# A change to a kernel

A Trainium2 kernel in raw Bass. Each change is traced through the code before it is run; then its result is given, and at the end why.

## The inputs

From the reference program:

~~~python
kernel_name = 'mk_sandwich_d1_jaxref_r4_64e541'
~~~

The reference program's inputs, by name, type and shape:

~~~text
L0_attn_x: float32 [2, 2048, 256]
L0_attn_Wq: float32 [256, 256]
L0_attn_Wk: float32 [256, 256]
L0_attn_Wv: float32 [256, 256]
L0_attn_Wo: float32 [256, 256]
L0_attn_q_norm_w: float32 [16]
L0_attn_k_norm_w: float32 [16]
L0_ffn_w1_w: float32 [1024, 256]
L0_ffn_w1_s: float32 [1024]
L0_ffn_w2_w: float32 [1024, 256]
L0_ffn_w2_s: float32 [1024]
L0_ffn_h1_w: float32 [1024, 1024]
L0_ffn_h1_s: float32 [1024]
L0_ffn_h2_w: float32 [1024, 1024]
L0_ffn_h2_s: float32 [1024]
L0_ffn_w3_w: float32 [256, 1024]
L0_ffn_w3_s: float32 [256]
~~~

## The kernel

This version passes the check below. Parts that the changes do not touch are left out, as marked.

~~~python
from contextlib import ExitStack
import numpy as np
import concourse.bass as bass
from concourse import mybir
F32 = mybir.dt.float32
F32R = mybir.dt.float32r
I32 = mybir.dt.int32
ALU = mybir.AluOpType
ACT = mybir.ActivationFunctionType
AX = mybir.AxisListType
P = 128
B, T, D = 2, 2048, 256
H, HD = 16, 16
# ... lines 14 to 17 left out
HC = HID // P
QH = 4
NU = B * H // QH
QW = 512
NQT = T // QW
# ... lines 23 to 27 left out
LN_EPS = 1e-5
RMS_EPS = 1e-6
MASKED = -1e30
TG = 4
NG = NT // TG
MAX_SCORE = 40.0
# ... lines 34 to 42 stand in the diff
    def __init__(self, nc, start):
        self.nc, self.at = nc, start
    def __call__(self, name, shape, dt=F32):
        t = self.nc.alloc_sbuf_tensor_at(name, shape, dt, offset=self.at)
        self.at += -(-4 * int(np.prod(shape[1:])) // 32) * 32
        return t
def at(it, per, n):
    return it * per + n
# ... lines 51 to 69 left out
def peeled(eng, n, body):
    body(0, True, False)
    with eng.Fori(1, n - 1) as it:
        body(it, False, False)
    body(n - 1, False, True)
# ... lines 75 to 100 left out
    out = []
    for k in range(2):
        for n, (items, _) in enumerate(banks):
            out += [(n, item) for item in items[k:k + 1]]
    return out
GROUPS = score_groups()
# ... lines 107 to 113 stand in the diff
FIRST = {}
for _i, (_qt, _banks, _) in enumerate(GROUPS):
    for _items, _ in _banks:
        FIRST.setdefault(_items[0][0] // KPQ, _i)
LAST = {qt: i for i, (qt, _, ends) in enumerate(GROUPS) if ends}
def build(nc, x, wq, wk, wv, wo, qw, kw, cos, sin, wffn, w1s, w2s, h1s, h2s, w3s, out):
    def dram(name, shape):
        return nc.dram_tensor(name, shape, F32, kind="Internal").ap()
    qk_parts = dram("qk_parts", [2, 2, B, H * HD, T])
    v_all = dram("v_all", [NU, P, TPB, QH * STRIP])
    neg_max = dram("neg_max", [B * H, T])
    attn_t = dram("attn_t", [B, H * HD, T])
    with ExitStack() as top:
# ... lines 127 to 129 left out
        g.kq_in = [top.enter_context(nc.semaphore(f"kq_in{i}")) for i in range(NQT)]
        g.wo_in = top.enter_context(nc.semaphore("wo_in"))
        g.v_in = [top.enter_context(nc.semaphore(f"v_in{i}")) for i in range(NQT)]
        g.psum = top.enter_context(nc.psum_tensor("psum", [P, 8 * QW], F32))
        g.bank = [g.psum[:, i * QW:(i + 1) * QW] for i in range(8)]
# ... lines 135 to 152 left out
        g.o_sb = [work(f"o_sb{i}", [P, QW]) for i in range(2)]
        g.den = work("den", [P, QW])
        g.o_norm = [work(f"o_norm{i}", [P, QW]) for i in range(2)]
        g.staged = work("staged", [P, W_CHUNK])
        probs_at = work.at
        g.probs = [work(f"probs{i}", [P, 2 * QW]) for i in range(NPB)]
        g.mid = Arena(nc, weights_at + H // QH * W_CHUNK * 4)
        after = Arena(nc, work_at)
        g.Wo = after("Wo", [P, DC, D])
        g.S = after("S_scales", [P, 4, HC])
# ... lines 163 to 170 left out
        g.rs = after("rs", [P, 3, TG])
        g.xs = after("xs", [P, 2, DC, QW], F32R)
        g.xfT = after("xfT", [P, DC, QW])
        first = prep(nc, g, Arena(nc, weights_at), g.mid, Arena(nc, work.at), Arena(nc, probs_at), x, wq, wk, wv,
                     qw, kw, cos, sin, qk_parts, v_all)
        heads = attention(nc, g, x, wo, wffn, w1s, w2s, h1s, h2s, w3s, qk_parts, v_all, attn_t, first)
# ... lines 177 to 183 stand in the diff
                first.gpsimd(pool)
                heads.gpsimd(pool)
            @block.scalar
            def _(act):
                heads.start_scalar(act)
                first.scalar(act)
                heads.scalar(act)
            @block.tensor
            def _(pe):
                first.tensor(pe)
                heads.tensor(pe)
            @block.vector
            def _(dve):
                first.vector(dve)
                heads.vector(dve)
        ffn(nc, g, after, Arena(nc, weights_at), wo, wffn, x, qk_parts, v_all, neg_max, attn_t, out)
def prep(nc, g, low, mid, high, probs_at, x, wq, wk, wv, qw, kw, cos, sin, qk_parts, v_all):
    ident, passed, bank = g.ident, g.passed, g.bank
# ... lines 202 to 209 left out
    mid.at = low.at
# ... lines 211 to 215 left out
    g.vst2 = mid("vst2", [P, 2, H // QH, QH * STRIP])
    vst = high("vst", [P, 2, H // QH, 2, QH * STRIP])
    C = high("C", [P, TPB, HD // 2])
    S = high("S", [P, TPB, HD // 2])
# ... lines 220 to 226 left out
    ms = high("ms", [P, 2, 2 * H])
    rms = high("rms", [P, 2, 2 * H])
    ri = high("ri", [P, 2, 2 * H])
# ... lines 230 to 237 left out
    p_tp = [bank[2 + i][:, 0:D].rearrange("p (c t) -> p c t", t=P) for i in range(2)]
    p_v = [bank[i][:, 0:D] for i in range(2)]
    p_qk = [bank[4 + i] for i in range(2)]
    p_tq = [bank[6 + i].rearrange("p (c t) -> p c t", t=P) for i in range(2)]
    x_in = [sem(f"x_in{i}") for i in range(NQT + 1)]
    w_in = sem("w_in")
# ... lines 244 to 258 left out
    v_ready = sem("v_ready")
# ... lines 260 to 267 left out
    lo_ready = sem("lo_ready")
    parts_out = [sem(f"parts_out{i}") for i in range(2)]
    v_out = [sem(f"v_out{i}") for i in range(2)]
    g.parts_out, g.v_out = parts_out, v_out
    NTILE = NQT * TG
    half = HD // 2
# ... lines 274 to 280 stand in the diff
        for j, w in enumerate((wq, wk, wv)):
            sp.dma_start(W[:, :, j * D:(j + 1) * D], w.rearrange("(c p) n -> p c n", p=P)).then_inc(w_in, 16)
        sp.dma_start(C[:], cos.rearrange("(t p) d -> p t d", p=P)).then_inc(tab_in, 16)
        sp.dma_start(S[:], sin.rearrange("(t p) d -> p t d", p=P)).then_inc(tab_in, 16)
        sp.dma_start(nw_raw[:, 0, :], qw.partition_broadcast(P)).then_inc(tab_in, 16)
        sp.dma_start(nw_raw[:, 1, :], kw.partition_broadcast(P)).then_inc(tab_in, 16)
        for it in range(1, NQT):
            load_x(it, piece_of(it))
        load_x(NQT, 2 * NQT - 1)
        def store(it, s):
# ... lines 291 to 293 left out
            sp.wait_ge(v_ready, at(it, TG, 2 * s + 2))
            sp.dma_start(v_all[0:H // QH].rearrange("u p k e -> p u k e")[:, :, keys:keys + 2],
                         vst[:, s]).then_inc(v_out[s], 16)
            for part, (buf, ready) in enumerate(((hi, hi_ready), (lo, lo_ready))):
# ... lines 298 to 303 left out
            sp.wait_ge(v_out[1], (it + 1) * 16)
            load_pair_piece(sp, qk_parts, g.QT, g.KT, 0, piece_of(it), g.kq_in[piece_of(it)])
            load_v_piece(sp, v_all, g.V, 0, piece_of(it), g.v_in[piece_of(it)])
        for it in range(NQT):
            store(it, 0)
# ... lines 309 to 314 stand in the diff
    def gpsimd(pool):
        pool.memset(ident[:], 0.0).then_inc(ident_ready, 1)
        pool.memset(g.eps[:, 0:1], LN_EPS).then_inc(eps_ready, 1)
        pool.memset(g.eps[:, 1:2], RMS_EPS).then_inc(eps_ready, 1)
        pool.memset(g.eps[:, 2:3], -0.5).then_inc(eps_ready, 1)
# ... lines 320 to 324 left out
        for n in range(NTILE):
# ... lines 326 to 331 left out
            pool.tensor_tensor(rd[:, s, :].rearrange("p (g d) -> p g d", d=HD),
                               rc[:, s, :].rearrange("p (g d) -> p g d", d=HD),
                               ri[:, s, :].unsqueeze(2).to_broadcast([P, 2 * H, HD]),
                               ALU.mult).then_inc(rd_ready, 1)
    def scalar(act):
# ... lines 337 to 339 left out
        def put_xn(n):
# ... lines 341 to 345 left out
        def put_xnT(n):
            s = n % 2
            act.wait_ge(xt_ready, n + 1)
            wait(act, qkv_ready, n - 1)
            nc.scalar.copy(xnT[:, s], p_tp[s]).then_inc(xnT_ready, 1)
# ... lines 351 to 358 left out
        put_xn(0)
        put_xn(1)
        put_xnT(0)
        group_std(1)
        for n in range(NTILE):
            s, it, j = n % 2, n // TG, n % TG
            if n + 2 < NTILE:
                put_xn(n + 2)
            if n + 1 < NTILE:
                put_xnT(n + 1)
# ... lines 369 to 372 left out
            nc.scalar.copy(vst[:, j // 2, :, s].rearrange("p u (h e) -> p u h e", e=STRIP)[:, :, :, 0:HD],
                           p_v[s].rearrange("p (u h e) -> p u h e", h=QH, e=HD)).then_inc(v_ready, 1)
# ... lines 375 to 384 left out
    def vector(dve):
# ... lines 386 to 426 left out
        def put_lo(n):
# ... lines 428 to 430 left out
            nc.vector.tensor_tensor(lo[:, h, :, s * P:(s + 1) * P], p_tq[s],
                                    hi[:, h, :, s * P:(s + 1) * P].bitcast(F32),
                                    ALU.subtract).then_inc(lo_ready, 1)
        for n in range(NTILE):
            s, it, j = n % 2, n // TG, n % TG
            if it < NQT - 1:
# ... lines 437 to 441 left out
                elif j == 2:
# ... lines 443 to 466 left out
    def turn_qk(pe, n):
        s = n % 2
        pe.wait_ge(rd_ready, n + 1)
        wait(pe, lo_ready, n - 1)
# ... lines 471 to 473 left out
    def tensor(pe):
        pe.wait_ge(ident_ready, 2)
        turn_x(pe, 0)
        pe.wait_ge(w_in, 48)
        for n in range(NTILE):
            s = n % 2
            if n + 1 < NTILE:
                turn_x(pe, n + 1)
            pe.wait_ge(xnT_ready, n + 1)
            wait(pe, rb_ready, n - 1)
            for c in range(DC):
                pe.matmul(p_qk[s], xnT[:, s, c, :], W[:, c, 0:2 * D], start=(c == 0), stop=(c == DC - 1))
            wait(pe, v_ready, n - 1)
            for c in range(DC):
                ins = pe.matmul(p_v[s], xnT[:, s, c, :], W[:, c, 2 * D:3 * D], start=(c == 0), stop=(c == DC - 1))
            ins.then_inc(qkv_ready, 1)
            if n >= 2:
                turn_qk(pe, n - 2)
    parts = Shared()
    parts.sync, parts.gpsimd, parts.scalar, parts.vector, parts.tensor = sync, gpsimd, scalar, vector, tensor
    parts.turn_qk, parts.n = turn_qk, NTILE
    parts.v_ready, parts.xnT_ready, parts.rb_ready, parts.sq_ready, parts.lo_ready = (
        v_ready, xnT_ready, rb_ready, sq_ready, lo_ready)
    return parts
def rotate(nc, qk, ra, rb, t1, t2):
    half = HD // 2
    qk4, ra4, rb4 = (t.rearrange("p (k h d) -> p k h d", k=2, d=HD) for t in (qk, ra, rb))
    nc.vector.tensor_tensor(ra4, qk4, t1.unsqueeze(2).to_broadcast([P, 2, H, HD]), ALU.mult)
    for a in range(2):
        ins = nc.vector.tensor_tensor(
            rb4[:, :, :, a * half:(a + 1) * half], qk4[:, :, :, (1 - a) * half:(2 - a) * half],
            t2[:, :, a * half:(a + 1) * half].unsqueeze(2).to_broadcast([P, 2, H, half]), ALU.mult)
# ... lines 506 to 509 left out
def prep_second(nc, g, s_, x, qk_parts, v_all, p_pp, bank_free):
# ... lines 511 to 524 left out
    ms = s_("ms2", [P, TG, 2 * H])
    rms = s_("rms2", [P, TG, 2 * H])
    ri = s_("ri2", [P, TG, 2 * H])
# ... lines 528 to 547 left out
    v_ready = sem("v_ready2")
# ... lines 549 to 553 left out
    lo_ready = sem("lo_ready2")
# ... lines 555 to 561 left out
    p.v_out, p.parts_out, p.lo_ready, p.ROUND = v_out, parts_out, lo_ready, ROUND
    p.lo_ready, p.tq_ready = lo_ready, tq_ready
# ... lines 564 to 567 left out
    def load_x(sp, u):
        wait_apart(sp, passed, xn_ready, at(u, TG, TG))
        sp.dma_start(x_t, xv[2 * NQT - 2 - u]).then_inc(x_in, 16)
    def store_v(sp, u, j):
        keys = (NQT - 1 - u) * KPQ + j
        wait_apart(sp, passed, v_ready, at(u, TG, j + 1))
        sp.dma_start(v_all[H // QH:NU].rearrange("u p k e -> p u k e")[:, :, bass.ds(keys, 1)],
                     vst[:, j % 2].unsqueeze(2)).then_inc(v_out[j % 2], 16)
    def store_parts(sp, u, j):
        tok = ((NQT - 1 - u) * KPQ + j) * P
        for part, (buf, ready) in enumerate(((hi, hi_ready), (lo, lo_ready))):
# ... lines 579 to 588 left out
    p.start_sync, p.load_x, p.store_v, p.store_parts, p.wait_parts, p.wait_v = (
        start_sync, load_x, store_v, store_parts, wait_parts, wait_v)
# ... lines 591 to 595 left out
    def put_xn(pool, u, j):
# ... lines 597 to 601 left out
    def put_rc(pool, u, j):
        wait_apart(pool, passed, rb_ready, at(u, TG, j + 1))
        pool.tensor_tensor(rc[:, j], ra[:], rb[:], ALU.add).then_inc(rc_ready, 1)
    def put_rd(pool, u, j):
# ... lines 606 to 608 left out
        pool.tensor_tensor(rd[:, j % 2].rearrange("p (g d) -> p g d", d=HD),
                           rc[:, j].rearrange("p (g d) -> p g d", d=HD),
                           ri[:, j].unsqueeze(2).to_broadcast([P, 2 * H, HD]), ALU.mult).then_inc(rd_ready, 1)
# ... lines 612 to 614 left out
    p.start_pool, p.put_xn, p.put_rc, p.put_rd, p.put_rstd = start_pool, put_xn, put_rc, put_rd, put_rstd
    def square(act, u, j):
        act.wait_ge(qk_made, at(u, TG, j + 1))
        act.wait_ge(ms_ready, at(u, TG, j + 1))
        nc.scalar.activation(sq[:], p_pp, ACT.Square).then_inc(sq_ready, 1)
# ... lines 620 to 623 left out
    p.square, p.root = square, root
# ... lines 625 to 628 left out
    def put_xnT(dve, u, j):
        wait_apart(dve, passed, xt_ready, at(u, TG, j + 3))
        nc.vector.tensor_copy(xnT[:], p_tp).then_inc(xnT_ready, 1)
# ... lines 632 to 638 left out
    def put_v(dve, u, j):
        wait_apart(dve, passed, v_made, at(u, TG, j + 1))
        wait_apart(dve, passed, v_out[j % 2], at(u, 32, 16 * (j // 2) + 16))
        nc.vector.tensor_copy(vst[:, j % 2].rearrange("p u (h e) -> p u h e", e=STRIP)[:, :, :, 0:HD],
                              p_v.rearrange("p (u h e) -> p u h e", h=QH, e=HD)).then_inc(v_ready, 1)
# ... lines 644 to 647 left out
    def split(dve, u, j):
        wait_apart(dve, passed, tq_ready, at(u, TG, j + 3))
        wait_apart(dve, passed, parts_out[j % 2], at(u, ROUND, 64 * (j // 2) + 64))
        nc.vector.tensor_copy(hi[:, j % 2], p_tq).then_inc(hi_ready, 1)
        wait_apart(dve, passed, hi_ready, at(u, TG, j + 1))
        nc.vector.tensor_tensor(lo[:, j % 2], p_tq, hi[:, j % 2].bitcast(F32), ALU.subtract).then_inc(lo_ready, 1)
    def next_stats(dve, u, part):
# ... lines 655 to 659 left out
        elif part == 2:
# ... lines 661 to 670 left out
    p.start_vector, p.put_xnT, p.turn, p.put_v, p.inverse, p.split, p.next_stats = (
        start_vector, put_xnT, turn, put_v, inverse, split, next_stats)
    def turn_x(pe, u, j, first):
        pe.wait_ge(xn_ready, at(u, TG, j + 1))
        if j:
            pe.wait_ge(v_ready, at(u, TG, j))
        elif first:
            bank_free(pe)
        else:
            pe.wait_ge(lo_ready, at(u, TG, 0))
# ... lines 681 to 688 left out
    def make_v(pe, u, j):
        pe.wait_ge(rb_ready, at(u, TG, j + 1))
        pe.wait_ge(sq_ready, at(u, TG, j + 1))
        for c in range(DC):
            ins = pe.matmul(p_v, xnT[:, c, :], W[:, c, 2 * D:3 * D], start=(c == 0), stop=(c == DC - 1))
        ins.then_inc(v_made, 1)
    def turn_qk(pe, u, j):
        pe.wait_ge(rd_ready, at(u, TG, j + 2))
        if j:
            pe.wait_ge(lo_ready, at(u, TG, j))
        else:
            pe.wait_ge(v_ready, at(u, TG, TG))
        for c in range(4):
            ins = pe.transpose(p_tq[:, c, :], rd[:, j % 2, c * P:(c + 1) * P], ident[:])
        ins.then_inc(tq_ready, 1)
    def tensor(pe, u, t, first):
        if t in X_AT:
# ... lines 706 to 713 stand in the diff
    return p
def load_quad_piece(sp, qk_parts, QT, KT, u, piece, landed):
    b, quad = u // (H // QH), u % (H // QH)
    for side, rows in ((0, (0, 0, 1, 1)), (1, (0, 1, 0, 1))):
        for r, part in enumerate(rows):
            src = qk_parts[part, side, b].rearrange("(q h d) t -> q d h t", h=QH, d=HD)[
# ... lines 720 to 722 left out
def load_pair_piece(sp, qk_parts, QT, KT, u, piece, landed):
    b, quad = u // (H // QH), u % (H // QH)
# ... lines 725 to 735 left out
def unbounded_attention(nc, g, s_, qk_parts, v_all, neg_max, attn_t):
# ... lines 737 to 741 left out
    V = s_("V_u", [P, TPB, QH, STRIP])
# ... lines 743 to 782 left out
    def sync(sp):
        with unbounded(sp):
            sp.nop().then_inc(fin_out, QH * 16)
            sp.dma_start(V[:], v_all.rearrange("u p k (h e) -> u p k h e", e=STRIP)[0]).then_inc(loaded, 16)
            for piece in range(NQT):
                load_quad_piece(sp, qk_parts, QS, KS, 0, piece, loaded)
            with sp.Fori(0, NU) as u:
                wait_apart(sp, passed, turned, u + 1)
                wait_apart(sp, passed, neg_ready, u + 1)
                sp.dma_start(neg_max.rearrange("(u h) (t p) -> u (h t) p", h=QH, p=P)[u],
                             neg[:].bitcast(F32)).then_inc(neg_out, 16)
                wait_apart(sp, passed, neg_out, at(u, 16, 16))
                for piece in range(NQT):
                    load_shift(sp, neg_max, QS, u, piece, shift_in)
                b, quad = u // (H // QH), u % (H // QH)
                for qt in range(NQT):
                    wait_apart(sp, passed, fin_ready, at(u, NQT, qt + 2))
                    for h in range(QH):
                        sp.dma_start(attn_t[b].rearrange("(q h d) t -> q h d t", h=QH, d=HD)[
                            quad, h, :, qt * QW:(qt + 1) * QW],
                            o_fin[h * STRIP:h * STRIP + HD, :]).then_inc(fin_out, 16)
                wait_apart(sp, passed, used, at(u, NI, NI))
                for piece in range(NQT):
                    load_quad_piece(sp, qk_parts, QS, KS, (u + 1) % NU, piece, loaded)
                sp.dma_start(V[:], v_all.rearrange("u p k (h e) -> u p k h e", e=STRIP)[(u + 1) % NU]).then_inc(loaded, 16)
            sp.wait_ge(fin_out, (NU * NQT + 1) * QH * 16)
            sp.wait_ge(loaded, (NU + 1) * NLOAD)
    def gpsimd(pool):
        with unbounded(pool):
# ... lines 812 to 817 left out
            with pool.Fori(0, NU) as u:
# ... lines 819 to 828 left out
    def scalar(act):
        with unbounded(act):
            with act.Fori(0, NU) as u:
# ... lines 832 to 835 left out
    def tensor(pe):
        with unbounded(pe):
            pe.wait_ge(consts_r, 2)
            pe.wait_ge(ones_ready, 1)
            with pe.Fori(0, NU) as u:
# ... lines 841 to 873 left out
    def vector(dve):
        with unbounded(dve):
# ... lines 876 to 881 left out
            with dve.Fori(0, NU) as u:
# ... lines 883 to 901 left out
    parts = Shared()
    parts.sync, parts.gpsimd, parts.scalar, parts.tensor, parts.vector = sync, gpsimd, scalar, tensor, vector
    return parts
def attention(nc, g, x, wo, wffn, w1s, w2s, h1s, h2s, w3s, qk_parts, v_all, attn_t, prepared):
    QT, KT, V, kq_in, v_in, passed, bank = g.QT, g.KT, g.V, g.kq_in, g.v_in, g.passed, g.bank
    ctx = g.ctx
    def sem(name):
# ... lines 909 to 915 stand in the diff
    probs_ready = sem("probs_ready")
    masked = sem("masked")
    probs_used = sem("probs_used")
    o_copied = sem("o_copied")
    den_ready = sem("den_ready")
# ... lines 921 to 924 left out
    def bank_free(pe):
        pe.wait_ge(prepared.lo_ready, prepared.n)
    second = prep_second(nc, g, g.mid, x, qk_parts, v_all, bank[7], bank_free)
    p_flag = bank[2][0:1, 0:1]
# ... lines 929 to 933 left out
        pe.wait_ge(worst_ready, 1)
        pe.wait_ge(ones_ready, 1)
        pe.matmul(p_flag, g.worst[:], g.ones[:], start=True, stop=True).then_inc(summed, 1)
    def put_flag(dve):
        dve.wait_ge(summed, 1)
# ... lines 939 to 951 stand in the diff
        def store_o(u, i, load):
            piece = NQT - 1 - i
            b, quad = u // (H // QH), u % (H // QH)
            wait_apart(sp, passed, o_ready, at(u, NQT, i + 1))
            if load:
                load_v_piece(sp, v_all, V, u + 1, piece, v_in[piece])
            for h in range(QH):
# ... lines 959 to 981 stand in the diff
            load_qk(u, 0)
            store_o(u, 2, True)
            store_o(u, 3, True)
        def body(u, last):
            n = u - H // QH
            for i, piece in enumerate(reversed(range(NQT))):
# ... lines 988 to 995 stand in the diff
        load_scales(sp, g, w1s, w2s, h1s, h2s, w3s, s_in)
        for s in range(2):
            sp.wait_ge(o_out[s], (NU * NQT // 2 + 1) * 64)
    def gpsimd(pool):
        second.start_pool(pool)
        def mask(buf, kinds):
            b0 = 0
            while b0 < len(kinds):
# ... lines 1004 to 1008 left out
                elif tri:
# ... lines 1010 to 1013 left out
                                                  pattern=[[0, v.shape[1]], [1, P]],
                                                  channel_multiplier=-1)
                b0 = m
            return ins
        def put_mask(u, i):
# ... lines 1019 to 1028 stand in the diff
                for put, j in BEHIND.get(i, []):
                    put(pool, u, j)
                if i == 57:
                    second.put_rstd(pool, u)
        with pool.Fori(H // QH, NU) as u:
            for i in MASKS:
                put_mask(u, i)
        pool.memset(g.ones[:], 1.0).then_inc(ones_ready, 1)
    def start_scalar(act):
        act.nop().then_inc(probs_ready, NSB)
    def scalar(act):
        nc.scalar.activation(g.warm[:], g.ident[:, 0:1], ACT.Exp)
        def body(u, more):
            for i, (qt, banks, ends) in enumerate(GROUPS):
                n = len(banks) * QW
                act.wait_ge(scores_ready, at(u, NGR, i + 1))
# ... lines 1045 to 1052 stand in the diff
            body(u, True)
        with act.Fori(H // QH, NU) as u:
            body(u, False)
        act.wait_ge(scores_ready, NU * NGR)
        for s in range(2):
            act.wait_ge(o_out[s], (NU // B * NQT // 2 + 1) * 64)
        load_wo(act, g, wo)
        first.load(act)
        first.scalar(act)
    def tensor(pe):
        pe.nop().then_inc(probs_used, NPB)
        def scores(u, i):
            qt, banks, _ = GROUPS[i]
            for piece in range(NQT):
                if i == FIRST[piece]:
                    pe.wait_ge(kq_in[piece], at(u, NDMA, NDMA))
            pe.wait_ge(probs_ready, at(u, NGR, i + 1))
            for n, (kb, h, q0, w, c) in in_turn(banks):
                rows = slice((h % 2) * PARTS, (h % 2 + 1) * PARTS)
                ins = pe.matmul(p_s[i % NSB][:, n * QW + c:n * QW + c + w],
                                KT[rows, h // 2, kb * P:(kb + 1) * P],
# ... lines 1074 to 1090 stand in the diff
                                    V[:, kb, h, :], probs[i % NPB][:, n * QW + c:n * QW + c + w],
# ... lines 1092 to 1111 stand in the diff
        pe.wait_ge(prepared.xnT_ready, prepared.n)
        scores(0, 1)
        prepared.turn_qk(pe, prepared.n - 1)
        pe.wait_ge(prepared.rb_ready, prepared.n)
        pe.wait_ge(prepared.sq_ready, prepared.n)
# ... lines 1117 to 1139 stand in the diff
            cols = slice(n * QW // 4, (n + m) * QW // 4)
            if n == 0:
                dve.wait_ge(den_ready, at(u, NQT, i + 1))
            nc.vector.reciprocal(den[:, cols], den[:, cols]).then_inc(rden_ready, m)
        def norm_o(u, i):
            dve.wait_ge(rden_ready, at(u, NQT * 4, 4 * i + 4))
            dve.wait_ge(o_out[i % 2], at(u, 128, 64 * (i // 2) + 64))
            nc.vector.tensor_tensor(o_norm[i % 2][:], o_sb[i % 2][:], den[:], ALU.mult).then_inc(o_ready, 1)
        def round_weights(chunk, quarter):
            cols = slice(quarter * QW, (quarter + 1) * QW)
            if quarter == 0:
                wait_apart(dve, passed, w_in, at(chunk, 16, 16))
            nc.vector.tensor_copy(g.Wr[:, chunk, cols], staged[:, cols]).then_inc(w_step, 1)
            wait_apart(dve, passed, w_step, at(chunk, WSTEPS, WSTEPS + 3 * quarter + 1))
            nc.vector.tensor_tensor(staged[:, cols], staged[:, cols], g.Wr[:, chunk, cols].bitcast(F32),
                                    ALU.subtract).then_inc(w_step, 1)
            wait_apart(dve, passed, w_step, at(chunk, WSTEPS, WSTEPS + 3 * quarter + 2))
            nc.vector.tensor_reduce(g.w_diff[:, bass.ds(chunk * 4 + quarter, 1)], staged[:, cols], AX.X, ALU.max,
                                    apply_absolute_value=True).then_inc(w_step, 1)
        for s in range(2):
            dve.wait_ge(g.parts_out[s], NQT * 64)
        with dve.Fori(0, H // QH) as u:
# ... lines 1162 to 1197 stand in the diff
            copy_o(u, 3)
            invert(u, 3, 0, 4)
            norm_o(u, 3)
        for s in range(2):
            dve.wait_ge(second.parts_out[s], NQT * second.ROUND + 64)
            dve.wait_ge(second.v_out[s], NQT * TG // 2 * 16 + 16)
# ... lines 1204 to 1215 stand in the diff
        dve.wait_ge(w_step, WSTEPS * (W_CHUNKS + 1))
# ... lines 1217 to 1223 stand in the diff
    eng.dma_start(g.at_in[:], attn_t[turn // (NG // B)].rearrange("(c p) t -> p c t", p=P)[
        :, :, bass.ds((turn % (NG // B)) * QW, QW)]).then_inc(landed, 16)
def load_x(eng, g, x, turn, landed):
    eng.dma_start(g.x_in[:], x.rearrange("(g t p) d -> g p t d", t=TG, p=P)[turn]).then_inc(landed, 16)
def project(pe, g, banks, y_made):
# ... lines 1229 to 1242 left out
def bank_tokens(bank):
    return bank.rearrange("p (j c t) -> p j c t", j=2, c=DC)
def split_xf(nc, dve, g, b, bank, ready, before):
    hi, lo = by_token(g.xs[:, 0], b), by_token(g.xs[:, 1], b)
    nc.vector.tensor_copy(hi, bank_tokens(bank)).then_inc(ready, 1)
    dve.wait_ge(ready, before + 1)
    nc.vector.tensor_tensor(lo, bank_tokens(bank), hi.bitcast(F32), ALU.subtract).then_inc(ready, 1)
# ... lines 1250 to 1271 left out
def mix_first(nc, g, x, attn_t, banks, tag, between_pe=None, between_dve=None):
# ... lines 1273 to 1277 left out
    split = sem("split")
# ... lines 1279 to 1283 left out
    def load(eng):
        load_at(eng, g, attn_t, 0, at_in)
        load_x(eng, g, x, 0, x_in)
# ... lines 1287 to 1289 left out
    def tensor(pe):
        pe.wait_ge(g.wo_in, 16)
        pe.wait_ge(at_in, 16)
        project(pe, g, banks, y_made)
        if between_pe:
            between_pe(pe)
        pe.wait_ge(step_m, MIX_STEPS)
        turn_xf(pe, g, banks, xt_ready)
# ... lines 1298 to 1301 left out
    def vector(dve):
# ... lines 1303 to 1321 left out
        for b in range(2):
            dve.wait_ge(xt_ready, b + 1)
            split_xf(nc, dve, g, b, banks[b], split, 2 * b)
        dve.wait_ge(split, 4)
    parts = Shared()
    parts.tensor, parts.scalar, parts.vector, parts.load, parts.wait_loads_used = (
        tensor, scalar, vector, load, wait_loads_used)
    return parts
def ffn(nc, g, s_, low, wo, wffn, x, qk_parts, v_all, neg_max, attn_t, out):
    passed, S, S3, xfT, xs, x2 = g.passed, g.S, g.S3, g.xfT, g.xs, g.x2
    if True:
# ... lines 1333 to 1344 left out
        NBK = 6
# ... lines 1346 to 1348 left out
        bank = g.bank[:NBK]
        p_mix = g.bank[NBK:]
        unbounded = unbounded_attention(nc, g, low, qk_parts, v_all, neg_max, attn_t)
        again = mix_first(nc, g, x, attn_t, p_mix, "_again")
        w_in = sem("w_in")
# ... lines 1354 to 1391 left out
        with nc.Block() as block:
            @block.sync
            def _(sp):
# ... lines 1395 to 1397 left out
                def body(it, first, last):
                    if not last:
                        wait_apart(sp, passed, y_made, at(it, TG, TG))
                        load_at(sp, g, attn_t, (it + 2) % NG, at_in)
                    if not first:
                        wait_apart(sp, passed, ob_ready, it)
                        store(it - 1)
                    if not last:
                        wait_apart(sp, passed, step_m, at(it, MIX_STEPS, MIX_X2))
                        load_x(sp, g, x, (it + 2) % NG, x_in)
                def program(exact):
                    if not exact:
                        for i in range(W_CHUNKS):
                            sp.dma_start(g.Wf[:, i, :], wffn[i]).then_inc(w_in, 16)
                        sp.wait_ge(w_in, W_CHUNKS * 16)
                    load_at(sp, g, attn_t, 1, at_in)
                    load_x(sp, g, x, 1, x_in)
                    peeled(sp, NG, body)
# ... lines 1416 to 1425 left out
            def _(pe):
                def wait_read(it, n):
# ... lines 1428 to 1430 left out
                    elif n >= 2 * HC:
                        pe.wait_ge(h23_ready, at(it, 2 * HC, 2 * HC + 2 * HC * turn + n - 2 * HC + 1))
                    elif n % 2:
# ... lines 1434 to 1436 left out
                def program(exact):
                    W1, W2, W3, H1, H2 = weights(g.Wr if exact else g.Wf)
                    order = [(p, c) for p in range(2) for c in range(HC - 1)] + [(0, HC - 1), (1, HC - 1)]
                    if not exact:
                        pe.wait_ge(w_in, W_CHUNKS * 16)
                    def body(it, first, last):
                        n = 0
                        def use(width, steps, *more):
                            nonlocal n
                            products = (steps,) + more
                            cuts = [range(len(steps) - 2), range(len(steps) - 2, len(steps))] if more else [range(len(steps))]
                            for ks in cuts:
                                for u, product in enumerate(products):
                                    if ks.start == 0:
                                        wait_read(it, n + u - NBK)
                                    for k in ks:
# ... lines 1453 to 1455 left out
                                        ins = pe.matmul(bank[(n + u) % NBK][:, 0:width], w, m, start=(k == 0),
                                                        stop=(k == len(product) - 1))
                                    if ks.stop == len(product):
# ... lines 1459 to 1468 left out
                        if not last:
                            pe.wait_ge(at_in, at(it, 16, 16))
                            project(pe, g, p_mix, y_made)
                        for layer, (W, src_s, src) in enumerate(((H1, ha_s, ha), (H2, hb_s, hb))):
                            if layer == 1 and not last:
# ... lines 1474 to 1478 left out
                            for m in range(HC):
                                col = slice(m * P, (m + 1) * P)
                                if exact:
                                    use(QW, [(W[:, c, col], src_s[:, p, c, :],
                                              2 * (layer * HC + c) + p if m == 0 else None) for p, c in order])
# ... lines 1484 to 1488 left out
                        if exact:
                            use(D, *[[(ha_s[:, p, c, toks[j]], W3[:, c, :], 2 * (2 * HC + c) + p if j == 0 else None)
                                      for p, c in order] for j in range(TG)])
# ... lines 1492 to 1494 left out
                    peeled(pe, NG, body)
                by_inputs(pe, program, unbounded.tensor, again.tensor)
            @block.scalar
            def _(act):
# ... lines 1499 to 1502 left out
                def program(exact):
                    def body(it, first, last):
                        for m in range(HC):
                            n = 2 * m
                            act.wait_ge(pe_ready, at(it, USES, n + 1))
                            act.wait_ge(h1_ready, at(it, HC, m + 1))
                            nc.scalar.activation(gate[m % 2][:], bank[n % NBK][:], ACT.Silu,
                                                 scale=S[:, 0, m:m + 1]).then_inc(gate_ready, 1)
                        if not first:
                            tail(it - 1)
                        if not last:
                            for k in range(2):
                                act.wait_ge(var_m, at(it, 2, k + 1))
                                nc.scalar.activation(g.sd[:, k], g.mv[:, k, :, 1], ACT.Sqrt).then_inc(std_m, 1)
                        for layer, whole_out in ((2, hb), (3, ha)):
                            for m in range(HC):
                                n = layer * HC + m
                                k = (layer - 1) * HC + m
                                act.wait_ge(pe_ready, at(it, USES, n + 1))
                                if exact:
                                    act.wait_ge(parts_ready, at(it, NPARTS, 2 * k + 2))
                                dst = temp[k % N_TEMP][:] if exact else whole_out[:, m, :]
                                nc.scalar.activation(dst, bank[n % NBK][:], ACT.Gelu,
                                                     scale=S[:, layer, m:m + 1]).then_inc(h23_ready, 1)
                    peeled(act, NG, body)
# ... lines 1528 to 1530 left out
            def _(dve):
# ... lines 1532 to 1534 left out
                def split(it, k, dst, m):
                    t = temp[k % N_TEMP]
                    nc.vector.tensor_copy(dst[:, 0, m], t[:]).then_inc(parts_ready, 1)
                    dve.wait_ge(parts_ready, at(it, NPARTS, 2 * N_TEMP + 2 * k + 1))
                    nc.vector.tensor_tensor(dst[:, 1, m], t[:], dst[:, 0, m].bitcast(F32),
                                            ALU.subtract).then_inc(parts_ready, 1)
# ... lines 1541 to 1557 left out
                def program(exact):
# ... lines 1559 to 1563 left out
                    def body(it, first, last):
                        for m in range(HC):
# ... lines 1566 to 1571 left out
                            nc.vector.scalar_tensor_tensor(out=dst, in0=bank[n % NBK][:], scalar=S[:, 1, m:m + 1],
                                                           in1=gate[m % 2][:], op0=ALU.mult,
                                                           op1=ALU.mult).then_inc(h1_ready, 1)
                            if exact:
                                dve.wait_ge(h1_ready, at(it, HC, 2 + m + 1))
                                split(it, m, ha_s, m)
                        if not first:
                            step_t = tail_start(it - 1)
                        if not last:
# ... lines 1581 to 1584 left out
                        if not first:
                            tail_end(it - 1, step_t)
                        if not last:
# ... lines 1588 to 1597 left out
                        for layer, dst in ((2, hb_s), (3, ha_s)):
                            if exact:
                                for m in range(HC):
                                    dve.wait_ge(h23_ready, at(it, 2 * HC, 2 * HC + (layer - 2) * HC + m + 1))
                                    split(it, (layer - 1) * HC + m, dst, m)
                            if layer == 2 and not last:
# ... lines 1604 to 1610 left out
                        for j in range(TG):
                            n = 4 * HC + j
                            dve.wait_ge(pe_ready, at(it, USES, n + 1))
                            nc.vector.tensor_tensor(y[:, j], bank[n % NBK][:, 0:D], S3[:], ALU.mult).then_inc(y_ready, 1)
                    peeled(dve, NG, body)
                    tail_end(NG - 1, tail_start(NG - 1))
                by_inputs(dve, program, unbounded.vector, again.vector)
def kernel(L0_attn_x, L0_attn_Wq, L0_attn_Wk, L0_attn_Wv, L0_attn_Wo, L0_attn_q_norm_w, L0_attn_k_norm_w,
# ... lines 1619 to 1630 left out
    arrays = {
# ... lines 1632 to 1635 left out
        "wffn": np.ascontiguousarray(np.concatenate(
# ... lines 1637 to 1647 left out
~~~

## The check

Each version is built for the chip and then run in the instruction-level simulator with its race detector on. The run must end, and the outputs must be finite and agree with the reference within bounds. A version can fail by a data race, a semaphore race, a deadlock, NaN or inf, wrong values, a read of memory that it has not written, or a refusal by the build. The simulator fills memory that was never written with NaN and refuses most reads of bytes that still belong to an earlier tile.

## Change 1, to the kernel above

~~~diff
--- before.py
+++ after.py
@@ -34,9 +34,11 @@
 W_CHUNK = 2048
 W_CHUNKS = (2 * D * HID + 2 * HID * HID + HID * D) // P // W_CHUNK
 WSTEPS = 12
-X_AT = (4, 8, 12, 16)
-TQ_AT = (23, 26, 29, 32)
-ROOT_AT = 44
+CYCLE = 4
+X_AT = (1, 4, 7, 10)
+TQ_AT = (14, 15, 16, 17)
+SPLIT_AT = (0, 13)
+ROOT_AT = 51
 class Shared:
     pass
 class Arena:
@@ -107,7 +109,7 @@
 NGR = len(GROUPS)
 NPB = 9
 NSB = 3
-LAG = 4
+LAG = 2
 assert NGR % NPB == 0 and NGR % NSB == 0
 HAS_TRI = [any(tri for _, tri in banks) for _, banks, _ in GROUPS]
 NMASK = sum(HAS_TRI)
@@ -177,7 +179,7 @@
         with nc.Block() as block:
             @block.sync
             def _(sp):
-                first.sync(sp)
+                first.sync(sp, lambda: heads.load_chunk(sp, 0))
                 heads.sync(sp)
             @block.gpsimd
             def _(pool):
@@ -274,7 +276,7 @@
     def piece_of(it):
         return NQT - 1 - it
     xv = x.rearrange("(n j p) d -> n p j d", j=TG, p=P)
-    def sync(sp):
+    def sync(sp, between):
         def load_x(n, group):
             sp.dma_start(X[:, n * TG:(n + 1) * TG, :], xv[group]).then_inc(x_in[n], 16)
         load_x(0, piece_of(0))
@@ -309,6 +311,8 @@
             if it:
                 load(it - 1)
             store(it, 1)
+            if it == 1:
+                between()
         sp.wait_ge(parts_out[0], NQT * 64)
         sp.wait_ge(v_out[0], NQT * 16)
         load(NQT - 1)
@@ -706,8 +710,8 @@
             turn_x(pe, u, X_AT.index(t), first)
         if t - 1 in X_AT:
             make_qk(pe, u, X_AT.index(t - 1))
-        if t - 3 in X_AT:
-            make_v(pe, u, X_AT.index(t - 3))
+        if t - 2 in X_AT:
+            make_v(pe, u, X_AT.index(t - 2))
         if t in TQ_AT:
             turn_qk(pe, u, TQ_AT.index(t))
     p.tensor = tensor
@@ -909,7 +913,8 @@
         return ctx.enter_context(nc.semaphore(name))
     o_sb, den, o_norm, staged, probs = g.o_sb, g.den, g.o_norm, g.staged, g.probs
     p_s = [g.psum[:, 2 * QW * i:2 * QW * (i + 1)] for i in range(NSB)]
-    p_o = bank[6]
+    def outputs(rich, order):
+        return bank[7 - order % 2] if rich else bank[6]
     w_in = sem("w_staged")
     w_step = sem("w_step")
     scores_ready = sem("scores_ready")
@@ -939,13 +944,15 @@
         nc.vector.scalar_tensor_tensor(out=g.fine[0:1, :], in0=p_flag, scalar=0.0, in1=g.qk_small_f[0:1, :],
                                        op0=ALU.is_le, op1=ALU.mult)
     first = mix_first(nc, g, x, attn_t, [bank[0], bank[1]], "_m", sum_flags, put_flag)
+    def load_chunk(sp, chunk):
+        sp.dma_start(staged[:], wffn[chunk]).then_inc(w_in, 16)
     def sync(sp):
         for s in range(2):
             sp.nop().then_inc(o_out[s], 64)
         second.start_sync(sp)
         def load_weights(chunk):
             wait_apart(sp, passed, w_step, at(chunk, WSTEPS, WSTEPS))
-            sp.dma_start(staged[:], wffn[chunk]).then_inc(w_in, 16)
+            load_chunk(sp, chunk)
         def load_qk(u, piece):
             wait_apart(sp, passed, scores_ready, at(u, NGR, LAST[piece] + 1))
             load_pair_piece(sp, qk_parts, QT, KT, u + 1, piece, kq_in[piece])
@@ -959,23 +966,22 @@
                 sp.dma_start(attn_t[b].rearrange("(q h d) t -> q h d t", h=QH, d=HD)[
                     quad, h, :, piece * QW:(piece + 1) * QW],
                     o_norm[i % 2][h * STRIP:h * STRIP + HD, :]).then_inc(o_out[i % 2], 16)
-        load_weights(0)
         with sp.Fori(0, H // QH) as u:
             second.store_v(sp, u, 0)
             second.store_v(sp, u, 1)
             second.wait_parts(sp, u)
             load_qk(u, 3)
+            second.load_x(sp, u)
             second.store_v(sp, u, 2)
-            second.load_x(sp, u)
             second.store_v(sp, u, 3)
             second.wait_v(sp, u + 1)
             store_o(u, 0, True)
             load_weights(u + 1)
+            load_qk(u, 2)
             second.store_parts(sp, u, 0)
-            load_qk(u, 2)
+            store_o(u, 1, True)
             second.store_parts(sp, u, 1)
             second.store_parts(sp, u, 2)
-            store_o(u, 1, True)
             load_qk(u, 1)
             second.store_parts(sp, u, 3)
             second.wait_parts(sp, u + 1)
@@ -988,8 +994,8 @@
                 if not last:
                     load_qk(u, piece)
                 store_o(u, i, not last)
-                if i % 2 == 0 and not last:
-                    load_weights(H // QH + 1 + 2 * n + i // 2)
+                if i < 2 and not last:
+                    load_weights(H // QH + 1 + 2 * n + i)
         with sp.Fori(H // QH, NU - 1) as u:
             body(u, False)
         body(NU - 1, True)
@@ -1019,10 +1025,10 @@
             wait_apart(pool, passed, probs_ready, at(u, NGR, i + 1 + NSB))
             mask(probs[i % NPB], [tuple(tri) for _, tri in GROUPS[i][1]]).then_inc(masked, 1)
         MASKS = [i for i in range(NGR) if HAS_TRI[i]]
-        BEHIND = {2: [(second.put_xn, 0)], 5: [(second.put_xn, 1), (second.put_rc, 0), (second.put_xn, 2),
-                                               (second.put_rc, 1), (second.put_xn, 3), (second.put_rc, 2)],
-                  35: [(second.put_rc, 3), (second.put_rd, 0), (second.put_rd, 1), (second.put_rd, 2)],
-                  57: [(second.put_rd, 3)]}
+        BEHIND = {2: [(second.put_xn, 0)],
+                  5: [(second.put_xn, 1), (second.put_rc, 0), (second.put_xn, 2), (second.put_rc, 1), (second.put_xn, 3)],
+                  35: [(second.put_rc, 2), (second.put_rc, 3)], 55: [(second.put_rd, 0)],
+                  57: [(second.put_rd, 1), (second.put_rd, 2), (second.put_rd, 3)]}
         with pool.Fori(0, H // QH) as u:
             for i in MASKS:
                 put_mask(u, i)
@@ -1045,8 +1051,8 @@
                 act.wait_ge(probs_used, at(u, NGR, i + 1))
                 nc.scalar.activation(probs[i % NPB][:, 0:n], p_s[i % NSB][:, 0:n],
                                      ACT.Exp).then_inc(probs_ready, 1)
-                if more and i - 6 in [2 * t for t in X_AT]:
-                    second.square(act, u, X_AT.index((i - 6) // 2))
+                if more and i % CYCLE == 0 and i // CYCLE - 2 in X_AT:
+                    second.square(act, u, X_AT.index(i // CYCLE - 2))
                 if more and i == ROOT_AT:
                     second.root(act, u)
         with act.Fori(0, H // QH) as u:
@@ -1074,17 +1080,18 @@
                                 QT[rows, h // 2, qt * QW + q0:qt * QW + q0 + w],
                                 start=True, stop=True)
             ins.then_inc(scores_ready, 1)
-        def values(u, i):
+        def values(u, i, rich):
             qt, banks, ends = GROUPS[i]
             order = NQT - 1 - qt
             if i == 0 or GROUPS[i - 1][0] != qt:
-                pe.wait_ge(o_copied, at(u, NQT, order + 1))
+                pe.wait_ge(o_copied, at(u, NQT, order + (0 if rich else 1)))
             if qt == NQT - 1:
                 piece = min(kb for items, _ in banks for kb, *_ in items) // KPQ
                 pe.wait_ge(v_in[piece], at(u, 16, 16))
             pe.wait_ge(probs_ready, at(u, NGR, i + 1 + NSB))
             if HAS_TRI[i]:
                 pe.wait_ge(masked, at(u, NMASK, sum(HAS_TRI[:i + 1])))
+            p_o = outputs(rich, order)
             for n, (items, _) in enumerate(banks):
                 for kb, h, q0, w, c in items:
                     ins = pe.matmul(p_o[h * STRIP:(h + 1) * STRIP, q0:q0 + w],
@@ -1092,21 +1099,30 @@
                                     start=(kb == KPQ * qt), stop=(kb == (0 if qt else 3)),
                                     skip_group_check=True)
             ins.then_inc(probs_used, 1)
-        def body(u, first, last, more):
-            for i in range(0, NGR, 2):
-                for k in range(i, i + 2):
-                    if k + NSB < NGR:
-                        scores(u, k + NSB)
+        def body(u, first, last, more, was_more):
+            def scores_of(*ks):
+                for k in ks:
+                    if k < NGR:
+                        scores(u, k)
                     elif not last:
-                        scores(u + 1, k + NSB - NGR)
+                        scores(u + 1, k - NGR)
+            def values_of(*ks):
+                for k in ks:
+                    if k >= 0:
+                        values(u, k, not more)
+                    elif not first:
+                        values(u - 1, NGR + k, not was_more)
+            for m in range(NGR // CYCLE):
+                i = m * CYCLE
+                scores_of(i + NSB, i + NSB + 1)
+                if more and m in SPLIT_AT:
+                    values_of(i - LAG, i - LAG + 1)
                 if more:
-                    second.tensor(pe, u, i // 2, first)
-                for k in range(i, i + 2):
-                    if k >= LAG:
-                        values(u, k - LAG)
-                    elif not first:
-                        values(u - 1, NGR + k - LAG)
-        pe.wait_ge(prepared.v_ready, prepared.n)
+                    second.tensor(pe, u, m, first)
+                scores_of(i + NSB + 2, i + NSB + 3)
+                if not (more and m in SPLIT_AT):
+                    values_of(i - LAG, i - LAG + 1)
+                values_of(i - LAG + 2, i - LAG + 3)
         scores(0, 0)
         prepared.turn_qk(pe, prepared.n - 2)
         pe.wait_ge(prepared.xnT_ready, prepared.n)
@@ -1117,23 +1133,25 @@
         scores(0, 2)
         assert NSB == 3
         pe.wait_ge(prepared.lo_ready, prepared.n)
-        body(0, True, False, True)
+        body(0, True, False, True, True)
         with pe.Fori(1, H // QH) as u:
-            body(u, False, False, True)
-        with pe.Fori(H // QH, NU - 1) as u:
-            body(u, False, False, False)
-        body(NU - 1, False, True, False)
+            body(u, False, False, True, True)
+        pe.wait_ge(second.lo_ready, NQT * TG)
+        body(H // QH, False, False, False, True)
+        with pe.Fori(H // QH + 1, NU - 1) as u:
+            body(u, False, False, False, False)
+        body(NU - 1, False, True, False, False)
         for i in range(LAG):
-            values(NU - 1, NGR - LAG + i)
+            values(NU - 1, NGR - LAG + i, True)
         pe.wait_ge(probs_ready, NU * NGR + NSB)
         first.tensor(pe)
     def vector(dve):
         dve.nop().then_inc(o_copied, 1)
         dve.nop().then_inc(w_step, WSTEPS)
         second.start_vector(dve)
-        def copy_o(u, i):
+        def copy_o(u, i, rich=False):
             dve.wait_ge(probs_used, at(u, NGR, LAST[NQT - 1 - i] + 1 + NPB))
-            nc.vector.tensor_copy(o_sb[i % 2][:], p_o).then_inc(o_copied, 1)
+            nc.vector.tensor_copy(o_sb[i % 2][:], outputs(rich, i)).then_inc(o_copied, 1)
             wait_apart(dve, passed, o_copied, at(u, NQT, i + 1 + 1))
             nc.vector.stream_shuffle(den[:], o_sb[i % 2][:], [HD] * STRIP).then_inc(den_ready, 1)
         def invert(u, i, n, m):
@@ -1162,36 +1180,36 @@
             round_weights(u, 0)
             second.put_xnT(dve, u, 0)
             second.turn(dve, u, 0)
+            second.put_v(dve, u, 0)
             round_weights(u, 1)
-            second.put_v(dve, u, 0)
             second.put_xnT(dve, u, 1)
             second.turn(dve, u, 1)
+            second.put_v(dve, u, 1)
             round_weights(u, 2)
-            second.put_v(dve, u, 1)
             second.put_xnT(dve, u, 2)
+            copy_o(u, 0)
             second.turn(dve, u, 2)
+            invert(u, 0, 0, 2)
+            second.put_v(dve, u, 2)
+            invert(u, 0, 2, 2)
+            norm_o(u, 0)
+            second.put_xnT(dve, u, 3)
             round_weights(u, 3)
-            second.put_v(dve, u, 2)
-            second.put_xnT(dve, u, 3)
-            copy_o(u, 0)
             second.turn(dve, u, 3)
-            invert(u, 0, 0, 1)
             second.put_v(dve, u, 3)
-            invert(u, 0, 1, 3)
-            norm_o(u, 0)
             second.inverse(dve, u)
+            copy_o(u, 1)
+            invert(u, 1, 0, 2)
+            second.split(dve, u, 0)
+            invert(u, 1, 2, 2)
+            norm_o(u, 1)
+            second.split(dve, u, 1)
             second.next_stats(dve, u, 0)
-            second.split(dve, u, 0)
+            second.split(dve, u, 2)
+            copy_o(u, 2)
             second.next_stats(dve, u, 1)
             second.next_stats(dve, u, 2)
-            second.split(dve, u, 1)
-            copy_o(u, 1)
-            invert(u, 1, 0, 2)
-            second.split(dve, u, 2)
-            invert(u, 1, 2, 2)
-            norm_o(u, 1)
             second.split(dve, u, 3)
-            copy_o(u, 2)
             invert(u, 2, 0, 4)
             norm_o(u, 2)
             second.next_stats(dve, u, 3)
@@ -1204,12 +1222,12 @@
         def body(u, last):
             n = u - H // QH
             for i in range(NQT):
-                copy_o(u, i)
+                copy_o(u, i, True)
                 invert(u, i, 0, 4)
                 norm_o(u, i)
-                if i == 0 or i == 2 and not last:
+                if i == 0 or i == 1 and not last:
                     for quarter in range(4):
-                        round_weights(H // QH + 2 * n + i // 2, quarter)
+                        round_weights(H // QH + 2 * n + i, quarter)
         with dve.Fori(H // QH, NU - 1) as u:
             body(u, False)
         body(NU - 1, True)
@@ -1217,7 +1235,7 @@
         nc.vector.tensor_reduce(g.worst[:], g.w_diff[:], AX.X, ALU.max).then_inc(worst_ready, 1)
         first.vector(dve)
     parts = Shared()
-    parts.start_scalar = start_scalar
+    parts.start_scalar, parts.load_chunk = start_scalar, load_chunk
     parts.sync, parts.gpsimd, parts.scalar, parts.tensor, parts.vector = sync, gpsimd, scalar, tensor, vector
     return parts
 def load_at(eng, g, attn_t, turn, landed):
~~~

### Trace

1. Hunks in order.
   - Constants: `CYCLE = 4`, new `X_AT`, `TQ_AT`, `SPLIT_AT`, `ROOT_AT`, and `LAG = 2`.
   - `first.sync(sp, lambda: ...)`: the load of weight chunk 0 moves into `prep`'s sync, buffer `staged`, semaphore `w_in`.
   - `make_v` comes two steps after `turn_x` instead of three (bank 7).
   - `outputs(rich, order)`: banks 7 and 6 in turn when rich, otherwise bank 6.
   - SP order of loads and stores, and chunk numbering `+ i` for i < 2.
   - Pool `BEHIND` table; ACT `square` placement.
   - PE `values` with `rich`, a new o_copied count, and a body in cycles of four. The line `pe.wait_ge(prepared.v_ready, prepared.n)` is removed before `scores(0, 0)`. A wait on `second.lo_ready` is added.
   - DVE: `copy_o` with `rich`, a reordered unit, and weight rounding for i = 0, 1.

2. Group count. NGR is a multiple of 9, and diagonal masks occur at 2, 5, 35 and 57. Per query tile the four heads need 6 diagonal groups plus 8 per earlier piece: 30 + 22 + 14 + 6 = 72. 72 // 4 = 18 cycles, m = 0..17, so `TQ_AT` ending at 17 fits. The listing of `score_groups` is partly left out, but the constants agree with 72.

3. Does the shorter lag block the PE? In cycle i it issues scores i+3 and i+4. scores(i+4) waits for probs_ready i+5, and the starting 3 makes that exp(i+1), whose scores were issued a cycle earlier. `values(i-2)` waits for exp(i-2). exp(k) needs probs_used k+1 with 9 given at the start, hence values(k-9). At i = 28 the last values issued are 28 and 29, which lets `copy_o(u, 0)` run; values(30) in m = 8 needs that copy. Nothing circular.

4. Does the bank 7 chain block? `turn_x(0)` is at m=1, `make_qk` at m=2 and `make_v` at m=3. The latter waits for sq_ready from `square`, after exp at i = 12. That needs scores 12, and PE has issued up to scores 16 before `second.tensor` at m=3. `turn_x(1)` at m=4 waits for v_ready 1, issued behind `make_v(0)`. For m=14, `turn_qk(0)` needs `put_rd` after mask 55, which needs exp 55; scores reach 60 by then. The root after exp 51 precedes it. `turn_qk(3)` at m=17 needs `split(2)`, behind `next_stats(0)` and its x load, which SP now issues earlier. Closed.

5. Are banks 6 and 7 reused too early when rich? Let g = 4u + order. `o_copied` starts at 1, so copy g-2 brings it to g. The rich wait is for g, so the previous user of the same bank is copied. At u=4, order 0 (g=16) takes bank 7, and `pe.wait_ge(second.lo_ready, NQT * TG)` waits for 16, the last reader of the prep bank. Order 1 (g=17, bank 6) waits for 17, which is copy 15, the last copy from bank 6 in u=3. The tail values of u=3 pass `not was_more` = False, bank 6, matching DVE's default `rich=False`. Closed.

6. Chunk 0 of `staged`: who reads it first? DVE rounds under w_in 16, and SP's next load waits for w_step. Chunks in the second half are 5 + 2n + i for loads and 4 + 2n + i for rounding. For n=0, the unit in the first loop loads up to chunk 4, and rounding i=0 uses 4, i=1 uses 5, loaded after i=0. The last body rounds only i=0, chunk 10, loaded at n=2, i=1. Consistent. `staged` sits below `probs_at`; whether a prep buffer in use overlaps it depends on arena lines left out.

7. What did the removed wait protect? In prep, `p_v = [bank[i][:, 0:D] for i in range(2)]` is banks 0 and 1. ACT reads them with `nc.scalar.copy(vst..., p_v[s]...).then_inc(v_ready, 1)`. `scores(0, 0)` writes bank 0 of `p_s[0]`, which is `g.psum[:, 0:2*QW]`: banks 0 and 1. The neighbouring waits divide the work: `xnT_ready` n guards banks 2 and 3 before `scores(0, 1)`, and `rb_ready` and `sq_ready` n guard banks 4 and 5 before `scores(0, 2)`. The v_ready wait guarded banks 0 and 1.

8. Does another wait replace it? NTILE = 16. In the last prep trip, n=15, PE does `wait(pe, v_ready, n - 1)`, i.e. 14, so copies of tiles 0..13 are done. It then writes `p_v[1]` for tile 15 and increments qkv_ready to 16. Then `turn_qk(pe, 13)` waits for rd_ready 14 and lo_ready 12, both about earlier tiles. Then comes `scores(0, 0)`.

9. Its own waits, with numbers. `kq_in[piece]` for groups starting in piece 3: that load is `load(0)` with `piece_of(0)` = 3, issued by SP in trip it=1 behind v_out[1] of 16, long before tiles 14 and 15. `probs_ready` ≥ 1 is met at once, since `start_scalar` gave 3 before `first.scalar`. Neither implies v_ready 15 or 16.

10. Could rd_ready 14 carry it indirectly? Pool's rd of tile 13 needs `ri`, from ACT's `rms`, whose ACT lines are left out. To help, tile 13's root would have to follow ACT's copy of tile 14 in queue order. The printed lines show no such edge, and `rms` has only two slots. The wait for v_ready ≥ 16 now stands nowhere on PE before these matmuls; `lo_ready` n comes only after `scores(0, 2)`.

11. Consequence. ACT's copy of tile 14 from bank 0 starts after PE's qkv_ready 15, while PE goes on to write 512 columns of bank 0 with `start=True`. The Trainium skill's PSUM page states that a TensorE write against a ScalarE read in one bank × quadrant is a collision, not arbitrated, so a semaphore must order them.

12. Forecast: the cycle schedule, the alternating output banks and the chunk numbering hold. The first fault met should be the unordered PE write of `scores(0, 0)` against ACT's last `p_v` read of bank 0, a data race on PSUM bank 0. The only doubt is a hidden ordering through the left-out ACT lines.

Verdict before the run: it fails with a data race (chance of passing: 14 in 100).

### Result

The version failed with a data race.

~~~text
PsumBankConflict: PSUM bank conflict (core 0): Activation READ(psum) and the earlier PE WRITE(psum) both use PSUM bank 0, partitions 0-31, and nothing orders them: the earlier instruction is PE instruction #153 and engine Activation is only synchronized with PE instructions through #140.
Prior Instruction I-3027 :  PE Matmult wait:S[probs_ready]>=1 out=[dt.float32@psum_set:[[4096, 128], [1, 512]]] in=[dt.float32r@QT_60_set+1536:[[4096, 64], [1, 512]], dt.float32r@KT_61_set+1536:[[4096, 64], [1, 128]]] start_tensor_calc=True stop_tensor_calc=True tile_size=(64, 128) tile_position=(0, 0)  update:S[scores_ready]++1
Current Instruction I-1966 : ACT TensorCopy wait:S[v_out1_b0]>=48 out=[dt.float32@vst_99_set+1024:[[2048, 128], [256, 4], [32, 4], [1, 16]]] in=[dt.float32@psum_set:[[4096, 128], [1, 256]]]  update:S[v_ready_b0]++1
~~~

## Trying a fix

Steps 7 to 11 found it: PE's write, instruction #153 under `probs_ready` >= 1, is `scores(0, 0)`; Activation's bank 0 read, slot `vst` +1024, is tile 14's `p_v` copy. Activation knows PE only through #140. The deleted `v_ready` wait must return before that write.

~~~diff
--- before.py
+++ after.py
@@ -1124,4 +1124,5 @@
                     values_of(i - LAG, i - LAG + 1)
                 values_of(i - LAG + 2, i - LAG + 3)
+        pe.wait_ge(prepared.v_ready, prepared.n)
         scores(0, 0)
         prepared.turn_qk(pe, prepared.n - 2)
~~~

`prepared.n` is 16, so all sixteen `v_ready` increments, hence both last `p_v` reads, precede the first write to banks 0 and 1. The kernel before the change had this wait at this place and finished, and the added chunk load waits for nothing, so a deadlock is unlikely. The remaining risk is a second fault hidden by the first: an overlap of the early load into `staged` with a prep buffer, or an order in the new cycle schedule. Chance of passing: 87 in 100.

The patched version passed the check.

The run confirms that `pe.wait_ge(prepared.v_ready, prepared.n)` orders the last prep copies before `scores(0, 0)`, and that no fault hidden behind the first stops the simulator's check; the patched version was not run on a chip. The patch cures the fault. It gives up one deleted line and the overlap of the first scores with those copies. The printed code shows no other place to mend.

## Why change 1 failed

The rule that decides the case is in the Trainium skill's PSUM page: engines that use one bank × quadrant must be ordered by a semaphore. Before the change, the wait for every `v_ready` increment protected banks 0 and 1 when prep handed them to the scores. By that page an overlap on a chip raises PSUM_COLLISION, can corrupt the read and is not arbitrated (not run).

The trace in hindsight. The forecast was right, and for the true cause. Steps 7 to 9 decided it, and they hold. Step 10 left an indirect edge through unprinted ACT lines open; the message settles that none orders the reported pair. Step 11 names the reported pair, tile 14 in bank 0. Step 2's group make-up and step 6's doubt over a `staged` overlap rested on left-out lines. The patched version keeps the rest of the change, so its pass agrees with steps 3 to 6 in the simulator.

To carry over. When a change drops a wait where one phase hands PSUM banks to the next, list the last readers of each bank and count whether any remaining wait covers the final tiles, because an in-loop wait of n - 1 leaves the last two copies open.
